# Attention kernel: the tail after the last batch is reworked (last mix, division, hi/lo split and output projection in halves), and the warm-up loop is regrouped

A Trainium2 kernel in raw Bass, reviewed for correctness before it was run.

## The reference

~~~python
import numpy as np
import jax
import jax.numpy as jnp
def _softmax(x, axis=-1):
    return jax.nn.softmax(x, axis=axis)
def _gelu(x):
    return jax.nn.gelu(x, approximate=True)
def _silu(x):
    return jax.nn.silu(x)
def _sigmoid(x):
    return jax.nn.sigmoid(x)
def _layernorm(x, axis=-1, eps=1e-05):
    m = jnp.mean(x, axis=axis, keepdims=True)
    v = jnp.var(x, axis=axis, keepdims=True)
    return (x - m) / jnp.sqrt(v + eps)
def _scatter_add(tgt, idx, src, axis=0):
    return tgt.at[idx].add(src)
def _segment_sum(src, seg, n):
    return jax.ops.segment_sum(src, seg, n)
kernel_name = 'mk_adj_preln_d1_adj_r2_1a02b4'
def setup_inputs(seed: int=0):
    np.random.seed(seed)
    _w = jnp.asarray
    def _rec_inputs():
        import jax
        import jax.numpy as jnp
        _gk = jax.random.key(seed)
        x = -0.0002928 + 1 * jax.random.normal(jax.random.fold_in(_gk, 1), (16, 512, 256), jnp.float32)
        _a = jax.random.bernoulli(jax.random.fold_in(_gk, 2), 0.03125, (512, 512))
        _a = jnp.logical_or(_a, jnp.swapaxes(_a, -1, -2))
        _a = jnp.logical_or(_a, jnp.eye(512, dtype=bool))
        _af = _a.astype(jnp.float32)
        adj = _af
        return (x, adj)
    x, adj = _rec_inputs()
    def _L0_gnn_setup():
        import jax, jax.numpy as jnp
        import numpy as np
        B, N, D, H = (4, 1024, 256, 8)
        HD = D // H
        key = jax.random.key(seed)
        ks = jax.random.split(key, 10)
        x = jax.random.normal(ks[0], (B, N, D), dtype=jnp.float32)
        adj = (jax.random.uniform(ks[1], (N, N)) < 0.1).astype(jnp.float32)
        s = 1.0 / np.sqrt(D)
        Wq = jax.random.normal(ks[2], (D, D), dtype=jnp.float32) * s
        Wk = jax.random.normal(ks[3], (D, D), dtype=jnp.float32) * s
        Wv = jax.random.normal(ks[4], (D, D), dtype=jnp.float32) * s
        Wo = jax.random.normal(ks[5], (D, D), dtype=jnp.float32) * s
        bq = jnp.zeros((D,), jnp.float32)
        bk = jnp.zeros((D,), jnp.float32)
        bv = jnp.zeros((D,), jnp.float32)
        bo = jnp.zeros((D,), jnp.float32)
        return {'x': x, 'adj': adj, 'Wq': Wq, 'bq': bq, 'Wk': Wk, 'bk': bk, 'Wv': Wv, 'bv': bv, 'Wo': Wo, 'bo': bo}
    _L0_gnn_all = _L0_gnn_setup()
    _L0_gnn_in = {k: v for k, v in _L0_gnn_all.items() if k in ('Wq', 'bq', 'Wk', 'bk', 'Wv', 'bv', 'Wo', 'bo')}
    del _L0_gnn_all
    return {'x': x, 'adj': adj, 'L0_gnn_Wq': _L0_gnn_in['Wq'], 'L0_gnn_bq': _L0_gnn_in['bq'], 'L0_gnn_Wk': _L0_gnn_in['Wk'], 'L0_gnn_bk': _L0_gnn_in['bk'], 'L0_gnn_Wv': _L0_gnn_in['Wv'], 'L0_gnn_bv': _L0_gnn_in['bv'], 'L0_gnn_Wo': _L0_gnn_in['Wo'], 'L0_gnn_bo': _L0_gnn_in['bo']}
def reference(x, adj, L0_gnn_Wq, L0_gnn_bq, L0_gnn_Wk, L0_gnn_bk, L0_gnn_Wv, L0_gnn_bv, L0_gnn_Wo, L0_gnn_bo):
    import jax
    import jax.numpy as jnp
    def _L0_gnn_ref(x, adj, Wq, bq, Wk, bk, Wv, bv, Wo, bo):
        import jax, jax.numpy as jnp
        import numpy as np
        B, N, D, H = (4, 1024, 256, 8)
        HD = D // H
        b, n, d = x.shape
        q = (x @ Wq + bq).reshape(b, n, H, HD)
        k = (x @ Wk + bk).reshape(b, n, H, HD)
        v = (x @ Wv + bv).reshape(b, n, H, HD)
        scores = jnp.einsum('bqhd,bkhd->bhqk', q, k) / jnp.sqrt(jnp.float32(HD))
        scores = scores + (1.0 - adj)[None, None, :, :] * -1000000000.0
        attn = jax.nn.softmax(scores, axis=-1)
        out = jnp.einsum('bhqk,bkhd->bqhd', attn, v).reshape(b, n, d)
        return out @ Wo + bo
    h = jnp.maximum(_layernorm(x, axis=-1), 0.0)
    x = x + _L0_gnn_ref(h, adj, L0_gnn_Wq, L0_gnn_bq, L0_gnn_Wk, L0_gnn_bk, L0_gnn_Wv, L0_gnn_bv, L0_gnn_Wo, L0_gnn_bo)
    return x
_drawn_inputs = setup_inputs
def setup_inputs(seed=0):
    import zlib
    import numpy as np
    out = dict(_drawn_inputs(seed))
    spreads = {'L0_gnn_bq': (0.0, 0.8),
     'L0_gnn_bk': (0.0, 0.8),
     'L0_gnn_bv': (0.0, 0.1),
     'L0_gnn_bo': (0.0, 0.1)}
    factors = {}
    for name, (base, spread) in spreads.items():
        noise = np.random.default_rng([zlib.crc32(name.encode()), seed]).standard_normal(out[name].shape)
        drawn = base * np.exp(spread * noise) if base else spread * noise
        out[name] = jnp.asarray(drawn.astype(out[name].dtype))
    for name, factor in factors.items():
        out[name] = (out[name] * factor).astype(out[name].dtype)
    return out
~~~

## The kernel before

This version passed the check below.

~~~python
from contextlib import ExitStack
import concourse.bass as bass
from concourse import mybir
ALU = mybir.AluOpType
ACT = mybir.ActivationFunctionType
F32 = mybir.dt.float32
F32R = mybir.dt.float32r
P = 128
HEADS = 8
GROUP = 4
EPS = 1e-5
STACKED = 4 * 16
BIG = 1e9
HUGE = 3.0e38
SCORES_AHEAD = 3
MASK_AHEAD = 3
EXP_AHEAD = 2
SCORE_BANKS = 3
RING = 4
DVE_TURNED = 3
WARMING = 32
MISC = 2
MIX_AT = (1, 2, 3, 4)
RECIP_1, TURN_H, Q_0, K_0, OUT_0, OUT_1, RECIP_0, Q_1, K_1, V_0, V_1 = 0, (1, 2), 3, 4, 5, 6, 7, 8, 9, 10, 11
RECIP_AT = (20, 2)
TURN_H_AT = (4, 5)
Q_AT = ((8, 9, 10), (21, 22, 23))
K_AT = ((11, 12, 13), (24, 25, 26))
OUT_AT = ((14, 15, 16), (17, 18, 19))
V_AT = ((27, 28, 28), (29, 30, 30))
STATS_AT = (0, 0)
VARIANCE_AT = 0
NORMAL_AT = 3
INVERT_AT = (15, 31)
DIVIDE_AT = (22, 5)
ATTN_HI_AT = (24, 7)
def graph_attention(nc, x, adj, wq, bq, wk, bk, wv, bv, wo, bo, out):
    NB, N, D = x.shape
    HD = D // HEADS
    R = N // P
    C = D // P
    TILES = HEADS * R
    GRAINS = TILES // GROUP
    GT = GROUP * R
    SCALE = float(HD) ** -0.5
    assert HD == 32 and R == 4 and C == 2 and GROUP * HD == P and NB % 2 == 0
    x_rows = x.rearrange("b (p r) d -> b p r d", r=R)
    out_rows = out.rearrange("b (p r) d -> b p r d", r=R)
    with ExitStack() as ctx:
        def sb(name, shape, dt=F32):
            return ctx.enter_context(nc.sbuf_tensor(name, shape, dt))
        def psum(name, shape):
            return ctx.enter_context(nc.psum_tensor(name, shape, F32))
        def sem(name):
            return ctx.enter_context(nc.semaphore(name))
        ident = sb("ident", [P, P])
        minus_half = sb("minus_half", [P, R])
        mask = sb("mask", [P, R, N])
        w_q, w_k, w_v, w_o = (sb(n, [P, 2, C, D], F32R) for n in ("w_q", "w_k", "w_v", "w_o"))
        bias_q = sb("bias_q", [P, C])
        bias_qs = sb("bias_qs", [P, C])
        bias_k = sb("bias_k", [P, C])
        bias_v = sb("bias_v", [P, D])
        bias_o = sb("bias_o", [P, D])
        x_in = sb("x_in", [P, R, D])
        residual = sb("residual", [P, 2, R, D])
        bn = sb("bn", [P, R, 6])
        meanvar = sb("meanvar", [P, R, 2])
        variance = sb("variance", [P, R])
        rstd = sb("rstd", [P, R])
        h = sb("h", [P, R, D])
        hT = sb("hT", [P, 2, C, N], F32R)
        full = sb("full", [P, 2, N])
        split = sb("split", [P, C, 4, N], F32R)
        stack = sb("stack", [P, 2, HEADS, 2, N], F32R)
        v = sb("v", [P, 2, R, D])
        masked = sb("masked", [P, RING, N])
        negmax = sb("negmax", [P, TILES])
        probs = sb("probs", [P, RING, N])
        sums = sb("sums", [P, 2, TILES])
        probsT = sb("probsT", [P, 4, GROUP, R, P])
        adj_in = probsT[:, 3].rearrange("p j k q -> p (j k q)").rearrange("p (r n) -> p r n", r=R)
        w_in = probsT[:, 2, 0:2].rearrange("p j k q -> p (j k q)").rearrange("p (i c d) -> p i c d", i=2, c=C)
        recip = sb("recip", [P, GT])
        recip_wide = sb("recip_wide", [P, R, GROUP, HD])
        recipT = sb("recipT", [P, N])
        attn_full = sb("attn_full", [P, 2, N])
        attnT = sb("attnT", [P, 2, 2, N], F32R)
        ps_scores = psum("ps_scores", [P, SCORE_BANKS, N])
        ps_turned = psum("ps_turned", [P, 2, R, P])
        ps_mixed = psum("ps_mixed", [P, R, P])
        ps_misc = psum("ps_misc", [P, MISC, N])
        w_loaded = [sem(f"w_loaded{i}") for i in range(4)]
        bias_loaded = sem("bias_loaded")
        ident_made, bias_scaled, mask_made = sem("ident_made"), sem("bias_scaled"), sem("mask_made")
        x_loaded = sem("x_loaded")
        bn_made, meanvar_made = sem("bn_made"), sem("meanvar_made")
        variance_made, rstd_made = sem("variance_made"), sem("rstd_made")
        h_made, residual_made = sem("h_made"), sem("residual_made")
        hT_ready, hT_hi_made, hT_lo_made = sem("hT_ready"), sem("hT_hi_made"), sem("hT_lo_made")
        qk_ready, full_made, hi_made, split_made = sem("qk_ready"), sem("full_made"), sem("hi_made"), sem("split_made")
        stacked = [sem(f"stacked{head}") for head in range(HEADS)]
        v_ready, v_made = sem("v_ready"), sem("v_made")
        scores_ready, masked_made, probs_made = sem("scores_ready"), sem("masked_made"), sem("probs_made")
        turned, turned_out_act, turned_out_dve = sem("turned"), sem("turned_out_act"), sem("turned_out_dve")
        mixed = sem("mixed")
        recip_made, recip_spread, w_hi_made, w_split = sem("recip_made"), sem("recip_spread"), sem("w_hi_made"), sem("w_split")
        recipT_ready, recipT_made = sem("recipT_ready"), sem("recipT_made")
        divided, attn_hi_made, attn_lo_made = sem("divided"), sem("attn_hi_made"), sem("attn_lo_made")
        out_ready, y_made = sem("out_ready"), sem("y_made")
        y_stored = [sem(f"y_stored{i}") for i in range(2)]
        def bank(place):
            return ps_misc[:, place % MISC]
        def last_in_bank(w):
            return (TILES - 1 - w % SCORE_BANKS) // SCORE_BANKS * SCORE_BANKS + w % SCORE_BANKS
        def row_tiles(ap):
            return ap.rearrange("p (r d) -> p r d", r=2)
        block = ctx.enter_context(nc.Block())
        def slots(eng, slot):
            slot(0, 0, True, False)
            with eng.Fori(0, NB // 2 - 1) as i:
                slot(i * 2 + 1, 1, False, False)
                slot(i * 2 + 2, 0, False, False)
            slot(NB - 1, 1, False, True)
        @block.sync
        def _(sp):
            def load_x(b):
                sp.dma_start(x_in[:], x_rows[b]).then_inc(x_loaded, 16)
            def load_x_when_free(b):
                sp.wait_ge(residual_made, b)
                sp.nop(nofuse=True)
                sp.wait_ge(h_made, b)
                sp.nop(nofuse=True)
                load_x(b)
            def stack_half(b, par, c):
                sp.wait_ge(split_made, b * 4 + 2 * c + 2)
                sp.nop(nofuse=True)
                for j in range(GROUP):
                    for s, q_part, k_part in ((0, 0, 2), (1, 0, 3), (2, 1, 2), (3, 1, 3)):
                        src = split[HD * j:HD * j + HD, c, q_part:k_part + 1:k_part - q_part, :]
                        sp.dma_start(stack[HD * s:HD * s + HD, par, GROUP * c + j].bitcast(F32),
                                     src.bitcast(F32)).then_inc(stacked[GROUP * c + j], 16)
            def store(b, par, half):
                sp.wait_ge(y_made, b * 2 + half + 1)
                sp.nop(nofuse=True)
                sp.dma_start(out_rows[b][:, 2 * half:2 * half + 2, :],
                             residual[:, par, 2 * half:2 * half + 2, :]).then_inc(y_stored[half], 16)
            def slot(b, par, first, last, load=True):
                if not last:
                    if not first:
                        sp.wait_ge(scores_ready, b * TILES)
                        sp.nop(nofuse=True)
                    stack_half(b + 1, 1 - par, 0)
                if not first:
                    store(b - 1, 1 - par, 0)
                    store(b - 1, 1 - par, 1)
                if not last:
                    if load:
                        load_x_when_free(b + 2)
                    stack_half(b + 1, 1 - par, 1)
            load_x(0)
            sp.dma_start(w_in[:, 0], wq.rearrange("(c p) n -> p c n", p=P)).then_inc(w_loaded[0], 16)
            sp.dma_start(w_in[:, 1], wk.rearrange("(c p) n -> p c n", p=P)).then_inc(w_loaded[1], 16)
            for i, src in enumerate((wv, wo)):
                sp.wait_ge(w_split, i + 1)
                sp.dma_start(w_in[:, i], src.rearrange("(c p) n -> p c n", p=P)).then_inc(w_loaded[2 + i], 16)
            load_x_when_free(1)
            stack_half(0, 0, 0)
            stack_half(0, 0, 1)
            slot(0, 0, True, False)
            with sp.Fori(0, NB // 2 - 2) as i:
                slot(i * 2 + 1, 1, False, False)
                slot(i * 2 + 2, 0, False, False)
            slot(NB - 3, 1, False, False)
            slot(NB - 2, 0, False, False, load=False)
            slot(NB - 1, 1, False, True)
            store(NB - 1, 1, 0)
            store(NB - 1, 1, 1)
            sp.wait_ge(y_stored[0], 16 * NB)
            sp.wait_ge(y_stored[1], 16 * NB)
        @block.gpsimd
        def _(pool):
            def inverse_deviation(b):
                pool.wait_ge(meanvar_made, b * R + R)
                if not isinstance(b, int) or b > 0:
                    pool.wait_ge(h_made, b)
                pool.nop(nofuse=True)
                pool.tensor_scalar(variance[:], meanvar[:, :, 1], EPS, None, ALU.add).then_inc(variance_made, 1)
                pool.wait_ge(variance_made, b + 1)
                pool.tensor_tensor(rstd[:], variance[:], minus_half[:], ALU.pow).then_inc(rstd_made, 1)
            def add_residual(b, par, fresh):
                pool.wait_ge(x_loaded, b * 16 + 16)
                if not fresh:
                    pool.wait_ge(y_stored[0], b * 16 - 16)
                    pool.wait_ge(y_stored[1], b * 16 - 16)
                pool.tensor_tensor(residual[:, par], x_in[:], bias_o[:].unsqueeze(1).to_broadcast([P, R, D]),
                                   ALU.add).then_inc(residual_made, 1)
            def lo_part(b, c, i):
                pool.wait_ge(hi_made, b * 4 + 2 * c + i + 1)
                pool.tensor_tensor(split[:, c, 2 * i + 1], full[:, i], split[:, c, 2 * i].bitcast(F32),
                                   ALU.subtract).then_inc(split_made, 1)
            def attn_lo(b, g):
                pool.wait_ge(attn_hi_made, b * 2 + g + 1)
                if not isinstance(b, int) or b > 0:
                    pool.wait_ge(out_ready, b * 2)
                pool.tensor_tensor(attnT[:, 1, g], attn_full[:, g], attnT[:, 0, g].bitcast(F32),
                                   ALU.subtract).then_inc(attn_lo_made, 1)
            def slot(b, par, first, last):
                if not last:
                    inverse_deviation(b + 1)
                if not first:
                    attn_lo(b - 1, 1)
                if not last:
                    lo_part(b + 1, 0, 0)
                    lo_part(b + 1, 0, 1)
                    add_residual(b + 1, 1 - par, first)
                attn_lo(b, 0)
                if not last:
                    lo_part(b + 1, 1, 0)
                    lo_part(b + 1, 1, 1)
            pool.memset(ident[:], 0.0).then_inc(ident_made, 1)
            pool.memset(minus_half[:], -0.5).then_inc(ident_made, 1)
            pool.wait_ge(ident_made, 2)
            pool.affine_select(out=ident[:], in_=ident[:], compare_op=ALU.not_equal, fill=1.0, base=0,
                               pattern=[[-1, P]], channel_multiplier=1).then_inc(ident_made, 1)
            inverse_deviation(0)
            pool.wait_ge(bias_loaded, 80)
            pool.tensor_scalar(bias_qs[:], bias_q[:], SCALE, None, ALU.mult).then_inc(bias_scaled, 1)
            add_residual(0, 0, True)
            slots(pool, slot)
            attn_lo(NB - 1, 1)
        @block.scalar
        def _(act):
            def exponentials(b, par, u):
                t = b * TILES + u
                w = u % TILES
                act.wait_ge(masked_made, t + 1)
                if not isinstance(b, int) or t >= RING:
                    act.wait_ge(turned, t + 1 - RING)
                act.activation(probs[:, w % RING], masked[:, w % RING], ACT.Exp, scale=-1.0,
                               bias=negmax[:, w:w + 1],
                               accum_out=sums[:, par, w:w + 1]).then_inc(probs_made, 1)
            def take_turned(b, u, first):
                grain, j = u // GROUP, u % GROUP
                act.wait_ge(turned, b * TILES + u + 1)
                if not first or grain >= 4:
                    act.wait_ge(mixed, b * (GRAINS // 2) + grain // 2 - 1)
                act.copy(probsT[:, grain % 4, j], ps_turned[:, u % 2]).then_inc(turned_out_act, 1)
            def hT_hi(b, c):
                act.wait_ge(hT_ready, b * C + c + 1)
                act.activation(hT[:, 0, c], bank(TURN_H[c]), ACT.Relu).then_inc(hT_hi_made, 1)
            def take_qk(b, c, i, fresh):
                act.wait_ge(qk_ready, b * 4 + 2 * c + i + 1)
                if not fresh:
                    act.wait_ge(split_made, b * 4 + 2 * c + i - 1)
                if i == 0:
                    act.activation(full[:, 0], bank((Q_0, Q_1)[c]), ACT.Identity, scale=SCALE,
                                   bias=bias_qs[:, c:c + 1]).then_inc(full_made, 1)
                else:
                    act.activation(full[:, 1], bank((K_0, K_1)[c]), ACT.Identity,
                                   bias=bias_k[:, c:c + 1]).then_inc(full_made, 1)
            def take_recipT(b, g, fresh):
                act.wait_ge(recipT_ready, b * 2 + g + 1)
                if not fresh:
                    act.wait_ge(divided, b * 2 + g)
                act.copy(recipT[:], bank((RECIP_0, RECIP_1)[g])).then_inc(recipT_made, 1)
            def attn_hi(b, g):
                act.wait_ge(divided, b * 2 + g + 1)
                if not isinstance(b, int) or b > 0:
                    act.wait_ge(out_ready, b * 2)
                act.copy(attnT[:, 0, g], attn_full[:, g]).then_inc(attn_hi_made, 1)
            def slot(b, par, first, last):
                for u in range(TILES):
                    ahead = u + EXP_AHEAD
                    if not last or ahead < TILES:
                        exponentials(b, par ^ (ahead >= TILES), ahead)
                    if u % GROUP != DVE_TURNED:
                        take_turned(b, u, first)
                    if not first:
                        if u == RECIP_AT[1] + 1:
                            take_recipT(b - 1, 1, False)
                        if u == ATTN_HI_AT[1]:
                            attn_hi(b - 1, 1)
                    if u == RECIP_AT[0] + 1:
                        take_recipT(b, 0, first)
                    if u == ATTN_HI_AT[0]:
                        attn_hi(b, 0)
                    if not last:
                        for c in range(C):
                            if u == TURN_H_AT[c] + 1:
                                hT_hi(b + 1, c)
                            if u == Q_AT[c][-1] + 1:
                                take_qk(b + 1, c, 0, False)
                            if u == K_AT[c][-1] + 1:
                                take_qk(b + 1, c, 1, False)
            act.dma_start(bias_q[:], bq.rearrange("(c p) -> p c", p=P),
                          allow_slow_non_contiguous=True).then_inc(bias_loaded, 16)
            act.dma_start(bias_k[:], bk.rearrange("(c p) -> p c", p=P),
                          allow_slow_non_contiguous=True).then_inc(bias_loaded, 16)
            act.dma_start(bias_v[:], bv.unsqueeze(0).to_broadcast([P, D])).then_inc(bias_loaded, 16)
            act.dma_start(bias_o[:], bo.unsqueeze(0).to_broadcast([P, D])).then_inc(bias_loaded, 16)
            act.dma_start(adj_in[:], adj.rearrange("(p r) k -> p r k", r=R)).then_inc(bias_loaded, 16)
            hT_hi(0, 0)
            hT_hi(0, 1)
            act.wait_ge(bias_scaled, 1)
            act.wait_ge(bias_loaded, 80)
            for c in range(C):
                take_qk(0, c, 0, c == 0)
                take_qk(0, c, 1, c == 0)
            for u in range(EXP_AHEAD):
                exponentials(0, 0, u)
            slots(act, slot)
            take_recipT(NB - 1, 1, False)
            attn_hi(NB - 1, 1)
        @block.vector
        def _(dve):
            def statistics(b, rows):
                if rows[0] == 0:
                    dve.wait_ge(x_loaded, b * 16 + 16)
                for r in rows:
                    dve.bn_stats(bn[:, r], x_in[:, r]).then_inc(bn_made, 1)
            def mean_and_variance(b):
                dve.wait_ge(bn_made, b * R + R)
                if not isinstance(b, int) or b > 0:
                    dve.wait_ge(variance_made, b)
                dve.nop(nofuse=True)
                for r in range(R):
                    dve.bn_aggr(meanvar[:, r], bn[:, r]).then_inc(meanvar_made, 1)
            def normalise(b):
                dve.wait_ge(meanvar_made, b * R + R)
                dve.wait_ge(rstd_made, b + 1)
                if not isinstance(b, int) or b > 0:
                    dve.wait_ge(hT_ready, b * C)
                for r in range(R):
                    last = dve.tensor_scalar(h[:, r], x_in[:, r], meanvar[:, r, 0:1], rstd[:, r:r + 1],
                                             ALU.subtract, ALU.mult)
                last.then_inc(h_made, 1)
            def mask_tile(b, u):
                t = b * TILES + u
                w = u % TILES
                r = w // GROUP % R
                dve.wait_ge(scores_ready, t + 1)
                if not isinstance(b, int) or t >= RING:
                    dve.wait_ge(probs_made, t + 1 - RING)
                dve.nop(nofuse=True)
                dve.tensor_tensor_reduce(out=masked[:, w % RING], in0=ps_scores[:, w % SCORE_BANKS],
                                         in1=mask[:, r], scale=-1.0, scalar=HUGE, op0=ALU.add,
                                         op1=ALU.min, accum_out=negmax[:, w:w + 1]).then_inc(masked_made, 1)
            def take_turned(b, u, first):
                grain = u // GROUP
                dve.wait_ge(turned, b * TILES + u + 1)
                if not first or grain >= 4:
                    dve.wait_ge(mixed, b * (GRAINS // 2) + grain // 2 - 1)
                dve.tensor_copy(probsT[:, grain % 4, DVE_TURNED], ps_turned[:, u % 2]).then_inc(turned_out_dve, 1)
            def hT_lo(b, c):
                dve.wait_ge(hT_hi_made, b * C + c + 1)
                dve.scalar_tensor_tensor(hT[:, 1, c], bank(TURN_H[c]), 0.0, hT[:, 0, c].bitcast(F32),
                                         ALU.max, ALU.subtract).then_inc(hT_lo_made, 1)
            def hi_part(b, c, i):
                dve.wait_ge(full_made, b * 4 + 2 * c + i + 1)
                if not isinstance(b, int) or b > 0:
                    for j in range(GROUP):
                        dve.wait_ge(stacked[GROUP * c + j], b * STACKED)
                dve.tensor_copy(split[:, c, 2 * i], full[:, i]).then_inc(hi_made, 1)
            def take_v(b, par, half):
                dve.wait_ge(v_ready, b * 2 + half + 1)
                dve.tensor_tensor(v[:, par, 2 * half:2 * half + 2], row_tiles(bank((V_0, V_1)[half])),
                                  bias_v[:].unsqueeze(1).to_broadcast([P, 2, D]), ALU.add).then_inc(v_made, 1)
            def invert_sums(b, par, g, fresh):
                dve.wait_ge(probs_made, b * TILES + GT * (g + 1))
                dve.reciprocal(recip[:], sums[:, par, GT * g:GT * g + GT]).then_inc(recip_made, 1)
                dve.wait_ge(recip_made, b * 2 + g + 1)
                if not fresh:
                    dve.wait_ge(recipT_ready, b * 2 + g)
                dve.tensor_copy(recip_wide[:], recip[:].rearrange("p (r j) -> p r j", j=GROUP)
                                .unsqueeze(3).to_broadcast([P, R, GROUP, HD])).then_inc(recip_spread, 1)
            def divide(b, g):
                dve.wait_ge(mixed, b * (GRAINS // 2) + 2 * g + 2)
                dve.wait_ge(recipT_made, b * 2 + g + 1)
                if not isinstance(b, int) or b > 0:
                    dve.wait_ge(attn_lo_made, b * 2 + g - 1)
                dve.tensor_tensor(attn_full[:, g], ps_mixed[:].rearrange("p r q -> p (r q)"), recipT[:],
                                  ALU.mult).then_inc(divided, 1)
            def take_y(b, par, half):
                dve.wait_ge(out_ready, b * 2 + half + 1)
                dve.wait_ge(residual_made, b + 1)
                dve.tensor_tensor(residual[:, par, 2 * half:2 * half + 2], row_tiles(bank((OUT_0, OUT_1)[half])),
                                  residual[:, par, 2 * half:2 * half + 2], ALU.add).then_inc(y_made, 1)
            def slot(b, par, first, last):
                for u in range(TILES):
                    ahead = u + MASK_AHEAD
                    if not last or ahead < TILES:
                        mask_tile(b, ahead)
                    if u % GROUP == DVE_TURNED:
                        take_turned(b, u, first)
                    for g in range(2):
                        if u == INVERT_AT[g]:
                            invert_sums(b, par, g, first and g == 0)
                    if u == DIVIDE_AT[1] and not first:
                        divide(b - 1, 1)
                    if u == DIVIDE_AT[0]:
                        divide(b, 0)
                    for half in range(2):
                        if u == OUT_AT[half][-1] + 1 and not first:
                            take_y(b - 1, 1 - par, half)
                    if not last:
                        for half in range(2):
                            if u == STATS_AT[half]:
                                statistics(b + 1, (2 * half, 2 * half + 1))
                        if u == VARIANCE_AT:
                            mean_and_variance(b + 1)
                        if u == NORMAL_AT:
                            normalise(b + 1)
                        for c in range(C):
                            if u == TURN_H_AT[c] + 2:
                                hT_lo(b + 1, c)
                            if u == Q_AT[c][-1] + 2:
                                hi_part(b + 1, c, 0)
                            if u == K_AT[c][-1] + 2:
                                hi_part(b + 1, c, 1)
                        for half in range(2):
                            if u == V_AT[half][-1] + 1:
                                take_v(b + 1, 1 - par, half)
            def split_weights(n, w, i):
                dve.wait_ge(w_loaded[n], 16)
                dve.tensor_copy(w[:, 0], w_in[:, i]).then_inc(w_hi_made, 1)
                dve.wait_ge(w_hi_made, n + 1)
                dve.tensor_tensor(w[:, 1], w_in[:, i], w[:, 0].bitcast(F32), ALU.subtract).then_inc(w_split, 1)
            statistics(0, range(R))
            mean_and_variance(0)
            split_weights(0, w_q, 0)
            normalise(0)
            split_weights(1, w_k, 1)
            hT_lo(0, 0)
            hT_lo(0, 1)
            for c in range(C):
                for i in range(2):
                    hi_part(0, c, i)
                    dve.wait_ge(hi_made, 2 * c + i + 1)
                    dve.tensor_tensor(split[:, c, 2 * i + 1], full[:, i], split[:, c, 2 * i].bitcast(F32),
                                      ALU.subtract).then_inc(split_made, 1)
            split_weights(2, w_v, 0)
            dve.wait_ge(bias_loaded, 80)
            for r in range(R):
                last = dve.tensor_scalar(mask[:, r].rearrange("p (k q) -> p k q", k=R),
                                         adj_in[:, r].rearrange("p (q k) -> p k q", k=R),
                                         1.0, BIG, ALU.subtract, ALU.mult)
            last.then_inc(mask_made, 1)
            take_v(0, 0, 0)
            take_v(0, 0, 1)
            split_weights(3, w_o, 1)
            dve.wait_ge(mask_made, 1)
            for u in range(MASK_AHEAD):
                mask_tile(0, u)
            slots(dve, slot)
            divide(NB - 1, 1)
            take_y(NB - 1, 1, 0)
            take_y(NB - 1, 1, 1)
        @block.tensor
        def _(pe):
            PARTS = ((0, 0), (0, 1), (1, 0))
            def scores(b, par, u):
                t = b * TILES + u
                w = u % TILES
                g, r, j = w // GT, w // GROUP % R, w % GROUP
                if r == 0:
                    pe.wait_ge(stacked[GROUP * g + j], (b + u // TILES) * STACKED + STACKED)
                back = SCORE_BANKS if w >= SCORE_BANKS else w + TILES - last_in_bank(w)
                if not isinstance(b, int) or t >= back:
                    pe.wait_ge(masked_made, t + 1 - back)
                pe.matmul(ps_scores[:, w % SCORE_BANKS], stack[:, par, GROUP * g + j, 0, r * P:r * P + P],
                          stack[:, par, GROUP * g + j, 1], start=True, stop=True).then_inc(scores_ready, 1)
            def turn(b, u, first):
                t = b * TILES + u
                pe.wait_ge(probs_made, t + 1)
                if not first or u >= 2:
                    if (u - 2) % GROUP == DVE_TURNED:
                        pe.wait_ge(turned_out_dve, b * GRAINS + (u - 2) // GROUP + 1)
                    else:
                        done = (u - 2) // GROUP * 3 + (u - 2) % GROUP + ((u - 2) % GROUP < DVE_TURNED)
                        pe.wait_ge(turned_out_act, b * (TILES - GRAINS) + done)
                for k in range(R):
                    last = pe.transpose(ps_turned[:, u % 2, k], probs[:, u % RING, k * P:k * P + P], ident[:])
                last.then_inc(turned, 1)
            def mix(b, par, pair, k, first):
                g, half = pair // 2, pair % 2
                if k == 0:
                    pe.wait_ge(turned_out_act, b * (TILES - GRAINS) + 6 * pair + 6)
                    pe.wait_ge(turned_out_dve, b * GRAINS + 2 * pair + 2)
                    pe.wait_ge(v_made, b * 2 + 2)
                    if half == 0 and not (first and g == 0):
                        pe.wait_ge(divided, b * 2 + g)
                for j in range(GROUP):
                    head = GROUP * g + j
                    last = pe.matmul(ps_mixed[HD * j:HD * j + HD, 2 * half:2 * half + 2],
                                     v[:, par, k, head * HD:head * HD + HD],
                                     probsT[:, 2 * half:2 * half + 2, j, k], start=(k == 0), stop=(k == R - 1))
                if k == R - 1:
                    last.then_inc(mixed, 1)
            def turn_recip(b, g):
                pe.wait_ge(recip_spread, b * 2 + g + 1)
                place = bank((RECIP_0, RECIP_1)[g])
                for r in range(R):
                    last = pe.transpose(place[:, r * P:r * P + P],
                                        recip_wide[:, r].rearrange("p j d -> p (j d)"), ident[:])
                last.then_inc(recipT_ready, 1)
            def turn_h(b, c):
                pe.wait_ge(h_made, b + 1)
                for r in range(R):
                    last = pe.transpose(bank(TURN_H[c])[:, r * P:r * P + P], h[:, r, c * P:c * P + P], ident[:])
                last.then_inc(hT_ready, 1)
            def project_qk(b, place, w, half, part):
                h_part, w_part = PARTS[part]
                for c in range(C):
                    last = pe.matmul(bank(place), w[:, w_part, c, half * P:half * P + P], hT[:, h_part, c],
                                     start=(part == 0 and c == 0), stop=(part == 2 and c == C - 1))
                if part == 2:
                    last.then_inc(qk_ready, 1)
            def project_rows(left, w, place, half, third, done):
                for n in range(4 * third, 4 * third + 4):
                    i, part, c = n // 6, n // 2 % 3, n % 2
                    r = 2 * half + i
                    left_part, w_part = PARTS[part]
                    last = pe.matmul(bank(place)[:, i * D:i * D + D], left[:, left_part, c, r * P:r * P + P],
                                     w[:, w_part, c], start=(part == 0 and c == 0), stop=(part == 2 and c == C - 1))
                if third == 2:
                    last.then_inc(done, 1)
            def pieces_of_last(b, u, next_projected, final=False):
                if u == RECIP_AT[1]:
                    if final:
                        pe.wait_ge(y_made, b * 2)
                        pe.wait_ge(recipT_made, b * 2 + 1)
                    else:
                        pe.wait_ge(v_made, b * 2 + 3)
                    turn_recip(b, 1)
                for half in range(2):
                    for third in range(3):
                        if u == OUT_AT[half][third]:
                            if third == 0:
                                pe.wait_ge(attn_lo_made, b * 2 + 2)
                                pe.wait_ge(recipT_made, b * 2 + 2)
                                if next_projected:
                                    pe.wait_ge(full_made, b * 4 + 9 + half)
                                elif not final:
                                    pe.wait_ge(v_made, b * 2 + 4)
                            project_rows(attnT, w_o, (OUT_0, OUT_1)[half], half, third, out_ready)
            def pieces_of_next(b, u, first, loading):
                n = b * 4
                if u == TURN_H_AT[0]:
                    if not loading:
                        pe.wait_ge(v_made, b * 2)
                    turn_h(b, 0)
                if u == TURN_H_AT[1]:
                    if not loading:
                        if first:
                            pe.wait_ge(v_made, b * 2 - 1)
                        else:
                            pe.wait_ge(recipT_made, b * 2 - 2)
                    turn_h(b, 1)
                for half in range(2):
                    for part in range(3):
                        if u == Q_AT[half][part]:
                            if part == 0 and half == 0:
                                pe.wait_ge(hT_hi_made, b * C + C)
                                pe.wait_ge(hT_lo_made, b * C + 1)
                                if loading:
                                    pe.wait_ge(w_split, 1)
                            if part == 2 and half == 0:
                                pe.wait_ge(hT_lo_made, b * C + C)
                            if part == 0 and half == 1:
                                if loading:
                                    pe.wait_ge(full_made, n + 2)
                                elif first:
                                    pe.wait_ge(recipT_made, b * 2 - 1)
                                    pe.wait_ge(full_made, n + 2)
                                else:
                                    pe.wait_ge(y_made, b * 2 - 2)
                            project_qk(b, (Q_0, Q_1)[half], w_q, half, part)
                        if u == K_AT[half][part]:
                            if part == 0 and half == 0 and loading:
                                pe.wait_ge(w_split, 2)
                            if part == 0 and half == 1:
                                if loading:
                                    pe.wait_ge(full_made, n + 1)
                                else:
                                    pe.wait_ge(recipT_made, b * 2 - 1)
                            project_qk(b, (K_0, K_1)[half], w_k, half, part)
                for half in range(2):
                    for third in range(3):
                        if u == V_AT[half][third]:
                            if third == 0:
                                pe.wait_ge(full_made, n + 3 + half)
                                if loading:
                                    pe.wait_ge(w_split, 3)
                            project_rows(hT, w_v, (V_0, V_1)[half], half, third, v_ready)
            def slot(b, par, first, last):
                for u in range(TILES):
                    ahead = u + SCORES_AHEAD
                    if not last or ahead < TILES:
                        scores(b, par ^ (ahead >= TILES), ahead)
                    turn(b, u, first)
                    if u % 8 in MIX_AT:
                        pair, k = u // 8 - 1, MIX_AT.index(u % 8)
                        if pair >= 0:
                            mix(b, par, pair, k, first)
                        elif not first:
                            mix(b - 1, 1 - par, GRAINS // 2 - 1, k, False)
                    if not first:
                        pieces_of_last(b - 1, u, not last)
                    if u == RECIP_AT[0]:
                        if first:
                            pe.wait_ge(hT_lo_made, b * C + 2 * C)
                            pe.wait_ge(full_made, b * 4 + 4 + 2)
                        else:
                            pe.wait_ge(y_made, b * 2 - 1)
                        turn_recip(b, 0)
                    if not last:
                        pieces_of_next(b + 1, u, first, False)
            pe.wait_ge(ident_made, 3)
            with pe.Fori(0, WARMING) as _:
                pe.transpose(ps_scores[:, 0, :P], ident[:], ident[:])
            for u in range(TILES):
                pieces_of_next(0, u, True, True)
            for u in range(SCORES_AHEAD):
                scores(0, 0, u)
            pe.wait_ge(w_split, 4)
            slots(pe, slot)
            for k in range(R):
                mix(NB - 1, 1, GRAINS // 2 - 1, k, False)
            for u in range(TILES):
                pieces_of_last(NB - 1, u, False, final=True)
_INS = ["x", "adj", "L0_gnn_Wq", "L0_gnn_bq", "L0_gnn_Wk", "L0_gnn_bk", "L0_gnn_Wv", "L0_gnn_bv",
        "L0_gnn_Wo", "L0_gnn_bo"]
def kernel(**inputs):
    import concourse.bacc as bacc
    import numpy as np
    from concourse.bass_utils import run_bass_kernel_spmd
    nc = bacc.Bacc("TRN2", target_bir_lowering=False, num_devices=1)
    arrays, args = {}, []
    for name in _INS:
        a = np.ascontiguousarray(inputs[name])
        arrays[f"in_{name}_dram"] = a
        args.append(nc.dram_tensor(f"in_{name}_dram", a.shape, mybir.dt.from_np(a.dtype), kind="ExternalInput").ap())
    shape = inputs["x"].shape
    args.append(nc.dram_tensor("out_0_dram", shape, F32, kind="ExternalOutput").ap())
    graph_attention(nc, *args)
    r = run_bass_kernel_spmd(nc, [arrays], core_ids=[0])
    return r.results[0]["out_0_dram"]
~~~

## The change

The change shortens the serial tail after the last batch. The last half of the head mix goes to a free score bank, so the vector engine can divide the first half while the tensor engine still mixes the second. The hi/lo split of the last attention group is done in two column halves on the scalar and vector engines instead of GpSimd. The final output projection runs its first contraction chunk before the second group is ready. The warm-up loop also issues four transposes per trip, for 28 in all.

~~~diff
--- before.py
+++ after.py
@@ -17,9 +17,9 @@
 EXP_AHEAD = 2
 SCORE_BANKS = 3
 RING = 4
 DVE_TURNED = 3
-WARMING = 32
+WARMING = 7
 MISC = 2
 MIX_AT = (1, 2, 3, 4)
 RECIP_1, TURN_H, Q_0, K_0, OUT_0, OUT_1, RECIP_0, Q_1, K_1, V_0, V_1 = 0, (1, 2), 3, 4, 5, 6, 7, 8, 9, 10, 11
 RECIP_AT = (20, 2)
@@ -89,8 +89,9 @@
         ps_scores = psum("ps_scores", [P, SCORE_BANKS, N])
         ps_turned = psum("ps_turned", [P, 2, R, P])
         ps_mixed = psum("ps_mixed", [P, R, P])
         ps_misc = psum("ps_misc", [P, MISC, N])
+        ps_end = ps_scores[:, 0, :2 * P].rearrange("p (r q) -> p r q", r=2)
         w_loaded = [sem(f"w_loaded{i}") for i in range(4)]
         bias_loaded = sem("bias_loaded")
         ident_made, bias_scaled, mask_made = sem("ident_made"), sem("bias_scaled"), sem("mask_made")
         x_loaded = sem("x_loaded")
@@ -227,9 +228,8 @@
             pool.wait_ge(bias_loaded, 80)
             pool.tensor_scalar(bias_qs[:], bias_q[:], SCALE, None, ALU.mult).then_inc(bias_scaled, 1)
             add_residual(0, 0, True)
             slots(pool, slot)
-            attn_lo(NB - 1, 1)
         @block.scalar
         def _(act):
             def exponentials(b, par, u):
                 t = b * TILES + u
@@ -310,9 +310,12 @@
             for u in range(EXP_AHEAD):
                 exponentials(0, 0, u)
             slots(act, slot)
             take_recipT(NB - 1, 1, False)
-            attn_hi(NB - 1, 1)
+            for half in range(2):
+                cols = slice(half * 2 * P, half * 2 * P + 2 * P)
+                act.wait_ge(divided, NB * 2 + half)
+                act.copy(attnT[:, 0, 1, cols], attn_full[:, 1, cols]).then_inc(attn_hi_made, 1)
         @block.vector
         def _(dve):
             def statistics(b, rows):
                 if rows[0] == 0:
@@ -452,9 +455,18 @@
             dve.wait_ge(mask_made, 1)
             for u in range(MASK_AHEAD):
                 mask_tile(0, u)
             slots(dve, slot)
-            divide(NB - 1, 1)
+            dve.wait_ge(recipT_made, NB * 2)
+            dve.wait_ge(out_ready, NB * 2 - 2)
+            for half in range(2):
+                cols = slice(half * 2 * P, half * 2 * P + 2 * P)
+                dve.wait_ge(mixed, NB * (GRAINS // 2) - 1 + half)
+                dve.tensor_tensor(attn_full[:, 1, cols], (ps_mixed[:, 0:2], ps_end)[half]
+                                  .rearrange("p r q -> p (r q)"), recipT[:, cols], ALU.mult).then_inc(divided, 1)
+                dve.wait_ge(attn_hi_made, NB * 2 + half)
+                dve.tensor_tensor(attnT[:, 1, 1, cols], attn_full[:, 1, cols], attnT[:, 0, 1, cols].bitcast(F32),
+                                  ALU.subtract).then_inc(attn_lo_made, 1)
             take_y(NB - 1, 1, 0)
             take_y(NB - 1, 1, 1)
         @block.tensor
         def _(pe):
@@ -481,9 +493,9 @@
                         pe.wait_ge(turned_out_act, b * (TILES - GRAINS) + done)
                 for k in range(R):
                     last = pe.transpose(ps_turned[:, u % 2, k], probs[:, u % RING, k * P:k * P + P], ident[:])
                 last.then_inc(turned, 1)
-            def mix(b, par, pair, k, first):
+            def mix(b, par, pair, k, first, end=False):
                 g, half = pair // 2, pair % 2
                 if k == 0:
                     pe.wait_ge(turned_out_act, b * (TILES - GRAINS) + 6 * pair + 6)
                     pe.wait_ge(turned_out_dve, b * GRAINS + 2 * pair + 2)
@@ -491,9 +503,10 @@
                     if half == 0 and not (first and g == 0):
                         pe.wait_ge(divided, b * 2 + g)
                 for j in range(GROUP):
                     head = GROUP * g + j
-                    last = pe.matmul(ps_mixed[HD * j:HD * j + HD, 2 * half:2 * half + 2],
+                    place = ps_end if end else ps_mixed[:, 2 * half:2 * half + 2]
+                    last = pe.matmul(place[HD * j:HD * j + HD],
                                      v[:, par, k, head * HD:head * HD + HD],
                                      probsT[:, 2 * half:2 * half + 2, j, k], start=(k == 0), stop=(k == R - 1))
                 if k == R - 1:
                     last.then_inc(mixed, 1)
@@ -524,15 +537,11 @@
                     last = pe.matmul(bank(place)[:, i * D:i * D + D], left[:, left_part, c, r * P:r * P + P],
                                      w[:, w_part, c], start=(part == 0 and c == 0), stop=(part == 2 and c == C - 1))
                 if third == 2:
                     last.then_inc(done, 1)
-            def pieces_of_last(b, u, next_projected, final=False):
+            def pieces_of_last(b, u, next_projected):
                 if u == RECIP_AT[1]:
-                    if final:
-                        pe.wait_ge(y_made, b * 2)
-                        pe.wait_ge(recipT_made, b * 2 + 1)
-                    else:
-                        pe.wait_ge(v_made, b * 2 + 3)
+                    pe.wait_ge(v_made, b * 2 + 3)
                     turn_recip(b, 1)
                 for half in range(2):
                     for third in range(3):
                         if u == OUT_AT[half][third]:
@@ -540,9 +549,9 @@
                                 pe.wait_ge(attn_lo_made, b * 2 + 2)
                                 pe.wait_ge(recipT_made, b * 2 + 2)
                                 if next_projected:
                                     pe.wait_ge(full_made, b * 4 + 9 + half)
-                                elif not final:
+                                else:
                                     pe.wait_ge(v_made, b * 2 + 4)
                             project_rows(attnT, w_o, (OUT_0, OUT_1)[half], half, third, out_ready)
             def pieces_of_next(b, u, first, loading):
                 n = b * 4
@@ -617,19 +626,35 @@
                     if not last:
                         pieces_of_next(b + 1, u, first, False)
             pe.wait_ge(ident_made, 3)
             with pe.Fori(0, WARMING) as _:
-                pe.transpose(ps_scores[:, 0, :P], ident[:], ident[:])
+                for _ in range(4):
+                    pe.transpose(ps_scores[:, 0, :P], ident[:], ident[:])
             for u in range(TILES):
                 pieces_of_next(0, u, True, True)
             for u in range(SCORES_AHEAD):
                 scores(0, 0, u)
             pe.wait_ge(w_split, 4)
             slots(pe, slot)
+            pe.wait_ge(y_made, NB * 2 - 2)
+            turn_recip(NB - 1, 1)
+            pe.wait_ge(masked_made, NB * TILES)
             for k in range(R):
-                mix(NB - 1, 1, GRAINS // 2 - 1, k, False)
-            for u in range(TILES):
-                pieces_of_last(NB - 1, u, False, final=True)
+                mix(NB - 1, 1, GRAINS // 2 - 1, k, False, end=True)
+            pe.wait_ge(attn_lo_made, NB * 2 - 1)
+            pe.wait_ge(recipT_made, NB * 2)
+            for c in range(C):
+                for half in range(2):
+                    if c == 1:
+                        pe.wait_ge(attn_lo_made, NB * 2 + half)
+                    for part, (left_part, w_part) in enumerate(PARTS):
+                        for i in range(2):
+                            r = 2 * half + i
+                            last = pe.matmul(bank((OUT_0, OUT_1)[half])[:, i * D:i * D + D],
+                                             attnT[:, left_part, c, r * P:r * P + P], w_o[:, w_part, c],
+                                             start=(c == 0 and part == 0), stop=(c == 1 and part == 2))
+                    if c == 1:
+                        last.then_inc(out_ready, 1)
 _INS = ["x", "adj", "L0_gnn_Wq", "L0_gnn_bq", "L0_gnn_Wk", "L0_gnn_bk", "L0_gnn_Wv", "L0_gnn_bv",
         "L0_gnn_Wo", "L0_gnn_bo"]
 def kernel(**inputs):
     import concourse.bacc as bacc
~~~

## The check

The check is the build for the chip, then a run in the instruction-level simulator with its race detector on. The run must end, and the outputs must be finite and agree with the reference within bounds. The ways it can end:

A. it passes
B. a data race: two accesses to the same memory (SBUF, PSUM or DRAM) that nothing orders, a PSUM bank conflict among them
C. a semaphore race: a wait that different increments can meet, or an increment or clear that is not ordered with a wait and can change what the wait sees
D. deadlock or hang: instructions wait on each other for ever, whether the build finds the cycle, the simulator stops, or the run times out
E. NaN or inf turns up in an output or on the way
F. wrong values: finite, but they differ from the reference by more than the check allows
G. a read of memory that was never written or still holds another tile's data, or an access out of bounds
H. the build refuses the kernel: no space, an operand or instruction that the hardware rules do not allow, or a check of the builder such as low-precision accumulation
I. the chip stops the program with an error

## The review, before the run

NB = 16, TILES = 32, GRAINS = 8, so `mixed` rises by 4 per batch. The steady-state slots keep their waits, so the risk lies in the tail.

**`attn_lo_made`, now raised by two engines.** This place deserves the least trust.
- GpSimd raises it 31 times; the last is `attn_lo(15, 0)` in its final slot. The vector engine then adds two more.
- PE waits for 31 (`NB * 2 - 1`), 32 and 33. The wait for 31 is meant to cover GpSimd's write of `attnT[:, 1, 0]`.
- Before its first increment, the vector tail waits for `recipT_made` 32, `out_ready` 30, `mixed` 63 and `attn_hi_made` 32.
- `out_ready` 30 proves only that GpSimd reached 30. `attn_hi_made` 32 and `recipT_made` 32 come from ACT, and `mixed` 63 comes from PE. None of them follows `attn_lo(15, 0)`.
- GpSimd signals nothing else after that operation, and only PE's tail waits for 31.
- If GpSimd is late, the vector increment takes the count from 30 to 31. PE then reads `attnT[:, 1, 0]` while GpSimd still owes the write. Two unordered increments can meet the same wait.
- The likely timing hides this, because GpSimd normally finishes first, but no line orders it.
- `split_made` is also raised by two engines, but there GpSimd waits for `hi_made` 5 or more, which follows the vector engine's four prologue increments. The tail has no such edge.

**Output accumulation groups.**
- `bank((OUT_0, OUT_1)[half])` holds two 256-column groups, i = 0 and i = 1, in one 2 KiB bank and on the same quadrants.
- The loop runs part, then i, with `start=(c == 0 and part == 0)` for both.
- The Trainium skill's PSUM page says a starting matmul clears the written bits of the whole bank over the quadrants it writes. The start of i = 1 therefore clears the bits of i = 0.
- At c = 0, part 1, the i = 0 matmul then overwrites its hi·hi product instead of adding to it.
- Rows r = 0 and r = 2 of batch 15 lose the main term of channels 0–127. That is a few tenths on outputs of order one.
- The old `project_rows` finished i = 0 before starting i = 1. This is a second real fault.

**Checked and found safe.**
- `ps_end` is score bank 0. `pe.wait_ge(masked_made, NB * TILES)` covers its last reader. PE then writes that bank while the vector engine reads `ps_mixed`, a different bank.
- In `mix`, the four j groups lie in four different quadrants, so keeping them open together across k is sound.
- `mixed`: pair 2 of batch 15 makes 63 and the end mix makes 64. The vector waits are 63 and 64.
- `divided`: 31 before the tail, then 32 and 33. ACT waits for `NB * 2 + half`.
- `attn_hi_made`: 31, then 32 and 33. The vector waits match.
- `attn_full[:, 1]` reuse: `out_ready` 30 implies `attn_lo_made` 30, so batch 14's readers are done. ACT's overwrite of `attnT[:, 0, 1]` inherits that order through `divided`.
- `recipT` reuse: `take_recipT(15, 1)` waits for `divided` 31, and the vector engine waits for `recipT_made` 32.
- Misc banks: RECIP_1 and OUT_1 are bank 0; OUT_0 and RECIP_0 are bank 1. `y_made` 30 and `recipT_made` 32 free them.
- `out_ready` rises twice in the tail, to 32, as `take_y` expects.
- No wait cycle: `turn_recip`, the ACT copy, the vector multiply, the ACT hi copy and the vector lo each need only earlier steps.
- Shapes: `place[HD*j:HD*j+HD]` is [32, 2, 128] against a [128, 2, 128] moving operand. The column slices are 256 wide.
- The warm-up transposes write only score bank 0, from PE itself.

The semaphore fault is met at PE's wait, before the projection runs. A detector that tests whether different increments can satisfy a wait should report it first.

A 5%, B 6%, C 47%, D 1%, E 1%, F 36%, G 1%, H 2%, I 1%

Forecast: C

## The result

The version failed with a semaphore race.

~~~text
SemaphoreRace: DVE (I-2700) increments semaphore 147:attn_lo_made from 31 to 32 and is not ordered after PE (I-4861)'s wait for it >= 31, which can be met by Pool (I-566) (incremented it to 31) and also by this update: on hardware the wait may pass after either.
~~~

## Why

**The fault.** Before the change only GpSimd raised `attn_lo_made`. Its increments came in program order, so a count of n meant that its first n writes were done. The change removes the last of them, `attn_lo(NB - 1, 1)`, and gives the work to the vector engine in two halves, on the same semaphore: `ALU.subtract).then_inc(attn_lo_made, 1)`.

**The counts**, with NB = 16. GpSimd runs `attn_lo(b, 0)` for 16 batches and `attn_lo(b - 1, 1)` for 15, so it stops at 31. The thirty-first increment belongs to `attn_lo(15, 0)`, which writes `attnT[:, 1, 0]`. The vector tail adds two, for 33. The tensor engine's `pe.wait_ge(attn_lo_made, NB * 2 - 1)` waits for 31 and means GpSimd's last write.

**What orders the vector engine's first increment.** In the tail it waits for four things:
- `recipT_made` 32, from ACT.
- `out_ready` 30, from PE. It follows batch 14's projections, which waited for `attn_lo_made` 30 only.
- `mixed` 63, from PE.
- `attn_hi_made` 32, from ACT.

None follows `attn_lo(15, 0)`. GpSimd signals nothing after that write, and the vector engine never waits for 31. In its slots the vector engine waits for at most 29, in `divide(15, 0)`.

If GpSimd is late, the vector engine therefore takes the count from 30 to 31 and PE passes on it. In the run GpSimd came first: the tool shows Pool reaching 31 and DVE going from 31 to 32. The report rests on the missing order, not on a bad value seen. The increment named is the one for half 0, since the other goes from 32 to 33.

**The repair.** None is shown. The smallest is one line in the vector tail, ahead of the half loop (not run):

`dve.wait_ge(attn_lo_made, NB * 2 - 1)`

Both vector increments then follow GpSimd's last one, so the count cannot reach 31 without it. By the code this removes the race: PE's read of `attnT[:, 1, 0]` is ordered after its write. It adds no cycle, because `attn_lo(15, 0)` needs only `attn_hi_made` 31 and `out_ready` 30, both independent of the vector tail. A semaphore of its own for the tail halves, with PE's waits for 32 and 33 moved to it and the wait for 31 kept, is another way (not run).

The first version's `split_made` suggests that the detector accepts ordered producers. Two engines raise it there, GpSimd's increments follow the vector engine's through `hi_made`, and that version passed.

**Lines with no part in this.** The warm-up regrouping, `ps_end`, the `mixed` and `divided` halves and the moved `turn_recip` do not touch this semaphore.

**What is not settled.** The new projection loop sets `start=(c == 0 and part == 0)` for both i, whose column groups share one bank and its quadrants. By the Trainium skill's page "PSUM — Partial Sum Buffer", the second start clears the written bits of the first group. The part 1 matmul for i = 0 then overwrites the hi·hi product. The semaphore line would not mend this. Adding `and i == 0` to the start condition follows that page's idiom for groups on disjoint columns (not run). The result reports only the race, so whether the values are wrong in the simulator is not shown.

## On a chip

The race could do harm on a chip: if GpSimd were late, PE could read `attnT[:, 1, 0]` before it was fully written and use an old lo part. The missing order rests on the code, and the Trainium skill's page "Trainium Architecture — The Big Picture" says engines synchronise only through semaphores. In the simulated run GpSimd came first, so the race's harm would depend on unusual timing, and no chip run is shown. The start flags discussed above are a separate matter: the clearing of written bits does not depend on such timing.

## The review in hindsight

The review was right, and named the semaphore, both producers and the wait that the tool later printed. The deciding step was to list every wait ahead of the vector engine's first increment and ask what each one proves: "`out_ready` 30 proves only that GpSimd reached 30." It then noted that GpSimd "signals nothing else after that operation", which closed the last possible indirect order.

The comparison with `split_made` was also useful. It shows that two producers alone are not the fault; the missing edge between them is.

Its 36% for wrong values came from the two interleaved accumulation groups. That suspicion is supported by the skill page but was not reached by the result. The review placed the race first in time and kept the two faults apart. No real flaw shows in the reasoning that led to the letter.

## What to carry to other kernels

When work moves from one engine to another but keeps its semaphore, a count may no longer say which engine's writes are done. For each wait, list the increments that could reach its value, and check that every later one is ordered after those the wait stands for. Totals that add up are not enough: here 31 + 2 = 33 matched the last wait, and the wait for 31 was still ambiguous. Two repairs to consider are to let the new producer wait for the old one's last count, or to give it its own semaphore and have the consumer wait on both; after either, check each wait again.
